# A change to a kernel

A Trainium2 kernel in raw Bass. Each change is traced through the code before it is run; then its result is given, and at the end why.

## The inputs

From the reference program:

~~~python
kernel_name = 'mk_gnn_resnorm_d2_gnn_r8_a703b8'
~~~

The reference program's inputs, by name, type and shape:

~~~text
x: float32 [6250, 160]
src: int32 [200000]
dst: int32 [200000]
edge_attr_16: float32 [200000, 16]
edge_attr_32: float32 [200000, 32]
edge_attr_4: float32 [200000, 4]
node_vec1: float32 [6250, 1]
L0_gnn_W1: float32 [64, 8, 64]
L0_gnn_W2: float32 [32, 8, 64]
L0_gnn_W3: float32 [64, 8, 32]
L0_gnn_W4: float32 [32, 8, 32]
L0_gnn_Wm: float32 [160, 160]
L0_gnn_bm: float32 [160]
L0_gnn_Wu: float32 [320, 160]
L0_gnn_bu: float32 [160]
L1_gnn_Wfc1: float32 [16, 64]
L1_gnn_Wfc2: float32 [64, 192]
L1_gnn_Wsc0: float32 [64, 64]
L1_gnn_Wsc1: float32 [32, 32]
L1_gnn_Wl1_0: float32 [64, 64]
L1_gnn_Wl1_1: float32 [32, 32]
L1_gnn_Wl2_s: float32 [96, 64]
L1_gnn_Wl2_v: float32 [96, 32]
L1_gnn_Wa: float32 [96, 1]
~~~

## The kernel

This version passes the check below. Parts that the changes do not touch are left out, as marked.

~~~python
import concourse.bass as bass
from concourse import mybir
from contextlib import ExitStack, nullcontext
import numpy as np
fp32 = mybir.dt.float32
bf16 = mybir.dt.bfloat16
i32 = mybir.dt.int32
ALU = mybir.AluOpType
ACT = mybir.ActivationFunctionType
AX = mybir.AxisListType
P = 128
N_NODES = 6250
# ... lines 13 to 64 left out
    def sb(n, s, d=fp32):
        return ctx.enter_context(nc.sbuf_tensor(f"{stage}{g.name}_{n}", s, d))
# ... lines 67 to 87 left out
        R.earlier = sb("earlier", [P, GROUPS, P], bf16)
# ... lines 89 to 129 left out
        last = nc.vector.tensor_tensor(
            tile[:, par, :, :], R.digits[:, d, bass.ds(step * GROUPS, GROUPS)].unsqueeze(2).broadcast_to([P, GROUPS, size]),
            C["iota"][:, 0:size].unsqueeze(1).broadcast_to([P, GROUPS, size]), ALU.is_equal)
# ... lines 133 to 138 left out
        last = nc.tensor.matmul(R.ps_h[:, q, :, :], hi, lo, start=start and q == 0, stop=stop and q == Q - 1)
# ... lines 140 to 191 left out
        first = done[0]
# ... lines 193 to 330 left out
def rank_scalar(nc, act, g, R, C, D, placing=True):
    def step(s, first):
# ... lines 333 to 335 left out
        nc.scalar.copy(R.hi_t[:, :, :], R.ps_t[:, :, :]).then_inc(R.s_hi_t_ready, 1)
        nc.scalar.copy(R.hi_t32[:, :, :], R.ps_t[:, :, :]).then_inc(R.s_hi_t_ready, 1)
# ... lines 338 to 408 left out
def load_attributes(engine, S, parts, t, r, size=CHUNK):
    for dram, at in parts:
# ... lines 411 to 425 left out
        at = bass.ds(c * CHUNK, CHUNK)
# ... lines 427 to 442 left out
def load_rank_constants(nc, ctx, sem, A, ident, ident16, iota, first, stage="", needed=None):
    G0, G1 = A["groupings"]
    def sb(n, s, d=fp32):
        return ctx.enter_context(nc.sbuf_tensor(stage + n, s, d))
# ... lines 447 to 476 left out
def gnn_kernel(nc, A, out, scratch):
    D0 = 160
    NS, NV = 64, 32
# ... lines 480 to 490 left out
    with outer:
# ... lines 492 to 497 left out
        sb = sb_in(outer)
# ... lines 499 to 516 left out
        msgs = nc.dram_tensor("messages", (TRASH + PAD_TILES * P, MSG), fp32, kind="Internal").ap()
# ... lines 518 to 520 left out
        with nc.cleanup_on_exit(), ExitStack() as ctx:
            sb, ps = sb_in(ctx), ps_in(ctx)
            def sem(n):
                return nc.alloc_semaphore(name=n)
            C = load_rank_constants(nc, ctx, sem, A, ident, ident16, iota, True)
            rel_t = sb("rel_t", [P, TILES, 4], mybir.dt.uint8)
            pos_f = sb("pos_f", [P, TILES])
            loc = sb("loc", [P, TILES], bf16)
            bucket = sb("bucket", [P, TILES], bf16)
            next_place = sb("next_place", [P, SRC_BUCKETS])
            base_i = sb("base_i", [1, EPOCHS], i32)
            neg_at = sb("neg_at", [P, TILES + 2 * EP], bf16)
# ... lines 533 to 539 stand in the diff
            quarter = sb("quarter", [P, 2])
            pad_place = sb("pad_place", [P, PAD_TILES])
            stage = sb("stage", [P, 2, EP, MSG])
            s_filled = sem("filled")
            s_w, s_set, s_nat = sem("w"), sem("set"), sem("nat")
            s_xw = [sem(f"xw{r}") for r in range(2)]
            attributes = A["edge_attr_32"].rearrange("p t w -> (p t) w").rearrange("(t i j) w -> i t (j w)", i=32, j=4)
            def load_nodes(sp, n, r):
                row = sp.value_load(base_i[0:1, bass.ds(n, 1)], min_val=0, max_val=NODE_ROWS - P)
                sp.dma_start(xw[:, r, :], A["x"][bass.ds(row, P), :]).then_inc(s_xw[r], 16)
# ... lines 550 to 555 left out
            with ExitStack() as pro:
# ... lines 557 to 569 left out
                first = sb("first", [P, BLOCKS])
# ... lines 571 to 573 left out
                one = sb("one", [P, 1])
                all_ones = sb("all_ones", [P, P])
                before = sb("before", [P, P])
# ... lines 577 to 603 left out
                with nc.Block() as block:
                    @block.sync
                    def _(sp):
                        flat_dst, flat_src = (A[n].rearrange("p t -> (p t)") for n in ("dst", "src"))
                        sp.wait_ge(s_blank, 2)
                        for tile, flat, s in ((src_t, flat_src, s_src_t), (dst_t, flat_dst, s_dst_t)):
                            sp.dma_start(tile[:, 0:FULL, :], flat[0:FULL * P * P].rearrange("(b p e) -> p b e", p=P, e=P)).then_inc(s, 16)
                            sp.dma_start(tile[0:REST, FULL, :], flat[FULL * P * P:].rearrange("(p e) -> p e", e=P)).then_inc(s, 16)
                        sp.dma_start(before[:, :], A["before"]).then_inc(s_made, 16)
                        sp.dma_start(pos_f[:, TILES - PAD_TILES:], A["pad_place"]).then_inc(s_made, 16)
                        sp.dma_start(group_no[:, :], A["group_no"]).then_inc(s_made, 16)
                        sp.dma_start(dst[:, :], A["dst"]).then_inc(s_dst, 16)
                        sp.dma_start(next_dst[:, :], A["next_dst"]).then_inc(s_next, 16)
                        sp.dma_start(first_i[:, :], flat_dst.rearrange("(o t e) -> o t e", o=1, e=P)[:, :, 0], allow_slow_non_contiguous=True).then_inc(s_first, 16)
# ... lines 618 to 624 stand in the diff
                        sp.dma_start(row_no[:, :], A["row_no"]).then_inc(s_set, 16)
                        sp.dma_start(pad_place[:, :], A["pad_place"]).then_inc(s_set, 16)
                        sp.wait_ge(s_base, 3)
                        for r in range(2):
                            load_nodes(sp, r, r)
                        sp.wait_ge(s_ends, 1)
                        sp.wait_ge(s_made, 16 * 9)
                        for k in range(0, SRC_BUCKETS, 2):
                            fill(sp, k)
                    @block.gpsimd
                    def _(pool):
                        nc.gpsimd.memset(src_t[:, FULL, :], 0).then_inc(s_blank, 1)
                        nc.gpsimd.memset(dst_t[:, FULL, :], 0).then_inc(s_blank, 1)
                        nc.gpsimd.memset(zeros[:, :], 0.0).then_inc(s_made, 16)
# ... lines 639 to 644 stand in the diff
                        nc.vector.memset(pos_f[:, 0:TILES - PAD_TILES], 0.0).then_inc(s_made, 16)
                        nc.vector.memset(neg_at[:, TILES:], 0.0).then_inc(s_made, 16)
                        dve.wait_ge(s_src_t, 32)
                        nc.vector.tensor_scalar(digit_t[:, :, :], src_t[:, :, :], 7, None, ALU.logical_shift_right).then_inc(s_digit, 1)
                        dve.wait_ge(s_digit, 1)
                        nc.vector.tensor_copy(bucket_t[:, :, :].rearrange("p b (j i) -> p b j i", j=4), digit_t[:, :, :].rearrange("p b (i j) -> p b j i", j=4)).then_inc(s_bucket_t, 1)
                        nc.vector.tensor_scalar(src_t[:, :, :], src_t[:, :, :], P - 1, None, ALU.bitwise_and).then_inc(s_digit, 1)
                        dve.wait_ge(s_digit, 2)
                        nc.vector.tensor_copy(local_t[:, :, :].rearrange("p b (j i) -> p b j i", j=4), src_t[:, :, :].rearrange("p b (i j) -> p b j i", j=4)).then_inc(s_local_t, 1)
# ... lines 654 to 761 left out
                    def _(act):
                        act.wait_ge(s_local_ps, 1)
                        nc.scalar.copy(loc[:, :], ps_x[:, :, :].rearrange("p a b -> p (a b)")[:, 0:TILES]).then_inc(s_local, 1)
                        for b in range(BLOCKS):
                            act.wait_ge(s_rel_ps, b + 1)
                            rows = P if b < FULL else REST
                            nc.scalar.copy(rel_t[:, b * P:b * P + rows, :].rearrange("p t j -> p j t"), ps_rel[:, b % 2, :, 0:rows]).then_inc(s_rel_t, 1)
                        for c in range(SPANS):
                            act.wait_ge(s_neg_ps, c + 1)
                            nc.scalar.copy(neg_at[:, c * SPANC:(c + 1) * SPANC], ps_w[:, 0:SPANC]).then_inc(s_neg_at, 1)
# ... lines 772 to 815 left out
                            if c:
                                pe.wait_ge(s_neg_at, c)
                            nc.tensor.matmul(ps_w[:, 0:SPANC], all_ones[0:1, :], neg_f[:, :, :].rearrange("o n k -> o (n k)")[:, c * SPANC:(c + 1) * SPANC],
                                             start=True, stop=True).then_inc(s_neg_ps, 1)
                        pe.wait_ge(s_ends, 1)
                        nc.tensor.matmul(ps_n[0:SRC_BUCKETS, 200:201], small[0:1, 5, :], one[0:1, :], start=True, stop=True).then_inc(s_end_ps, 1)
                        pe.wait_ge(s_past, 1)
                        nc.tensor.matmul(ps_n[0:1, 0:GROUPS_MAX], one[0:SRC_BUCKETS, :], past[0:SRC_BUCKETS, :], start=True, stop=True).then_inc(s_group_ps, 1)
# ... lines 824 to 830 stand in the diff
                masked = sb("masked", [P, EP * 4, 32])
                turned = sb("turned", [P, 2, 2, EP * P])
                eq = sb("eq2", [P, 2, SPANC], bf16)
                found = sb("found", [P, SPANC])
                place = sb("place", [P, 2, EP], i32)
                ps_y = [ps(f"ps_y{b}", [P, 512]) for b in range(3)]
                ps_m = [ps(f"ps_m{b}", [P, 512]) for b in range(4)]
                ps_at = ps("ps_at", [P, 512])
                s_blank_y = sem("blank_y")
                s_ones, s_eq, s_run, s_took, s_next = (sem(n) for n in ("ones2", "eq2", "run2", "took2", "next2"))
                s_fresh, s_kept = sem("fresh2"), sem("kept2")
                s_at, s_sel, s_xt_ps, s_y, s_ev = sem("at"), sem("sel"), sem("xt_ps"), sem("y"), sem("ev")
                s_mask, s_turn, s_attr = sem("mask"), sem("turn"), sem("attr")
# ... lines 844 to 849 stand in the diff
                one_row = spare[0][:, 0:P]
                row_q = spare[0][:, P:P + QUADS]
                node_q = spare[0][:, 1024:1024 + 4 * QUADS].bitcast(i32).rearrange("o (a q) -> o a q", q=QUADS)
                wide = spare[1][:, 0:3 * QUADS].rearrange("o (a q) -> o a q", q=QUADS)
                limit = spare[1][:, 2048:2048 + 2 * NODES_OUT].rearrange("o (a q) -> o a q", q=NODES_OUT)
                n_wide = spare[1][:, 2560:2564]
                s_src_q, s_dst_q, s_quad, s_flat_q, s_quad_ps, s_row_ps, s_wide = (sem(n) for n in ("src_q", "dst_q", "quad", "flat_q", "quad_ps", "row_ps", "wide"))
                s_tabs = sem("tabs")
# ... lines 858 to 862 left out
                F1, F2, F3, F4 = 512 ** -0.5 * h, 768 ** -0.5 * h, 512 ** -0.5 * h, 256 ** -0.5 * h
                S_, X_, Y_, Z_ = slice(NV, NV + NS), slice(0, NV), slice(NV + NS, P), slice(P, D0)
                BZ, BS, BX, BY = (slice(8 * b, 8 * b + 8) for b in range(4))
                with nc.Block() as block:
                    @block.sync
                    def _(sp):
                        sp.wait_ge(s_mask, 2)
                        load_attributes(sp, 1)
                        with sp.Fori(1, EPOCHS // 2) as t:
                            for r in range(2):
                                sp.wait_ge(s_xt_ps, t * 2 + (r - 1))
# ... lines 874 to 884 left out
                    def _(pool):
                        for r in range(2):
                            nc.gpsimd.memset(by_node[:, r, :, :], 0.0).then_inc(s_blank_y, 1)
                        def scatter(t, r, first=False):
# ... lines 889 to 894 left out
                            for g in range(PAIRS0):
                                pool.wait_ge(s_mev, n * PAIRS0 + (BANKS + g + 1))
# ... lines 897 to 909 left out
                    def _(dve):
# ... lines 911 to 918 left out
                        def places(t, at, key, fresh, s, lo, hi):
# ... lines 920 to 940 left out
                            cols = slice(SPANC, 2 * SPANC) if at is None else bass.ds(at, SPANC)
# ... lines 942 to 960 left out
                        def masks(t, r, first=False):
                            n = t * 2 + r
                            dve.wait_ge(s_nat, n * 64 + 64)
                            if not first:
                                dve.wait_ge(s_msg, n * PAIRS0)
# ... lines 966 to 968 left out
                            dve.wait_ge(s_at, n + 1)
                            at = ps_rel.unsqueeze(2).broadcast_to([P, EP * 4, 32])
                            for half in range(2):
                                if not first or half:
                                    dve.wait_ge(s_turn, n * 2 + half)
                                nc.vector.scalar_tensor_tensor(masked[:, :, :], at, quarter[:, half:half + 1], nat[:, :, :].rearrange("p t (j w) -> p (t j) w", w=32),
                                                               ALU.is_equal, ALU.mult).then_inc(s_mask, 1)
                                dve.wait_ge(s_mask, n * 2 + (half + 1))
# ... lines 977 to 983 stand in the diff
                            n = t * 2 + r
                            if not first:
                                dve.wait_ge(s_xt_ps, t * 2 + (r - 1))
                            at = neg_at[:, bass.ds(n * EP, EP)].unsqueeze(2).broadcast_to([P, EP, VW])
                            offset = iota[:, 0:VW].unsqueeze(1).broadcast_to([P, EP, VW])
                            nc.vector.scalar_tensor_tensor(sel[:, r, :].rearrange("p (k v) -> p k v", v=VW), at, node_no[:, 0:1], offset,
                                                           ALU.add, ALU.is_equal).then_inc(s_sel, 1)
                        def quad_tables():
# ... lines 992 to 998 left out
                            parts = ((slice(0, P), slice(0, QB)), (slice(0, QR), slice(QB, QB + 1)))
# ... lines 1000 to 1045 left out
                                    places(t, *span, *((FIRST_UNITS, UNITS) if r else (0, FIRST_UNITS)))
                        with dve.Fori(1, SPAN_PAIRS) as c:
                            pair(c, SPANC, c * UNITS, False, None)
                        with dve.Fori(1, SPANS - 1) as s:
                            pair(s * SPAN_PAIRS, (s + 1) * SPANC, 0, True, s)
                            with dve.Fori(1, SPAN_PAIRS) as c:
                                pair(s * SPAN_PAIRS + c, (s + 1) * SPANC, c * UNITS, False, None)
                        with dve.Fori((SPANS - 1) * SPAN_PAIRS, EPOCHS // 2) as t:
                            pair(t)
# ... lines 1055 to 1086 stand in the diff
                            if not first:
                                act.wait_ge(s_out[r], t * (16 * EP))
                            nc.scalar.copy(stage[:, r, :, D0 + 1], loc[:, bass.ds(n * EP, EP)]).then_inc(s_loc, 1)
# ... lines 1090 to 1117 stand in the diff
                            for r in range(2):
                                epoch(t, r, t)
                        with act.Fori((SPANS - 1) * SPAN_PAIRS, EPOCHS // 2 - 1) as t:
                            for r in range(2):
                                epoch(t, r, (SPANS - 1) * SPAN_PAIRS)
                        for r in range(2):
                            epoch(EPOCHS // 2 - 1, r, (SPANS - 1) * SPAN_PAIRS, last=True)
                        for c, table in enumerate((src_q, dst_q)):
                            for b in range(QB + 1):
                                rows = P if b < QB else QR
                                act.wait_ge(s_quad_ps, c * (QB + 1) + b + 1)
                                nc.scalar.copy(table[:, b * P:b * P + rows, :].rearrange("p j v -> p v j"),
# ... lines 1130 to 1142 stand in the diff
                        W12, W34 = slice(0, 512), slice(512, 768)
                        XS, XX, XY, XZ = slice(0, 64), slice(64, 96), slice(96, 128), slice(0, 32)
                        def step_a(n):
                            pe.wait_ge(s_ev, n * YEV + 2)
# ... lines 1147 to 1166 stand in the diff
                                                            by_attr[:, r, k, :, half], start=(half == 0), stop=(half == 1))
# ... lines 1168 to 1198 stand in the diff
                            for r in range(2):
                                epoch(t, r)
                        for r in range(2):
                            epoch(EPOCHS // 2 - 1, r, ahead=False)
                        pe.wait_ge(s_mev, EPOCHS * PAIRS0 + BANKS)
                        for c in range(2):
                            flat = by_node[:, c, :, :].rearrange("p c w -> p (c w)")[:, 0:4 * QUAD_EDGES].rearrange("p (b e) -> p b e", e=QUAD_EDGES)
                            for b in range(QB + 1):
                                rows = P if b < QB else QR
# ... lines 1208 to 1210 left out
                                for v in range(QUAD):
                                    last = nc.tensor.transpose(ps_m[b][:, v * P:v * P + rows], flat[0:rows, b, :].rearrange("p (e v) -> p v e", v=QUAD)[:, v, :],
# ... lines 1213 to 1232 left out
        with nc.cleanup_on_exit(), ExitStack() as ctx:
# ... lines 1234 to 1249 left out
            with nc.Block() as block:
# ... lines 1251 to 1275 left out
                def _(act):
# ... lines 1277 to 1281 left out
                    def copy(w, r):
                        act.wait_ge(s_tp, w + 1)
                        nc.scalar.copy(acc_a[:, bass.ds(w * P, P)], ps_ta[r][:, 0:P]).then_inc(s_ta, 1)
                    with act.Fori(0, MIDDLE // 2) as t:
                        for r in range(2):
                            copy(t * 2 + r, r)
                    act.wait_ge(s_wc_ps, 1)
                    nc.scalar.copy(wc_a[:, :], ps_g[0][:, 0:D0]).then_inc(s_wc, 1)
                    nc.scalar.copy(w_rest[64:REST, :], ps_g[1][0:NV + 1, 0:D0]).then_inc(s_wc, 1)
                    with act.Fori(MIDDLE // 2, NODE_TILES // 2) as t:
                        for r in range(2):
                            copy(t * 2 + r, r)
# ... lines 1294 to 1302 left out
                def _(dve):
# ... lines 1304 to 1329 left out
                    def copy(w, r):
                        dve.wait_ge(s_tp, w + 1)
                        nc.vector.tensor_copy(acc_b[:, bass.ds(w * P, P)], ps_tb[r][0:NV + 1, 0:P]).then_inc(s_tb, 1)
                    with dve.Fori(0, MIDDLE // 2) as t:
                        for r in range(2):
                            copy(t * 2 + r, r)
# ... lines 1336 to 1338 left out
                    with dve.Fori(MIDDLE // 2, NODE_TILES // 2) as t:
                        for r in range(2):
                            copy(t * 2 + r, r)
                @block.tensor
                def _(pe):
# ... lines 1344 to 1357 left out
                    def turn(w, r, first):
                        if not first:
                            pe.wait_ge(s_ta, w - 1)
                            pe.wait_ge(s_tb, w - 1)
                        nc.tensor.transpose(ps_ta[r][:, 0:P], acc[:, w, 0:P], ident[:, :])
                        nc.tensor.transpose(ps_tb[r][0:NV + 1, 0:P], acc[:, w, P:W1_], ident[:, :]).then_inc(s_tp, 1)
                    for w in range(NODE_TILES):
# ... lines 1365 to 1370 left out
                        turn(w, w % 2, w < 2)
# ... lines 1372 to 1416 left out
        with nc.cleanup_on_exit(), ExitStack() as ctx:
# ... lines 1418 to 1421 left out
            CX, CS, CY, CZ = 0, NV, NV + NS, P
            w_es = sb("w_es", [P, 8, P])
            w_ex = sb("w_ex", [P, 8, NV + NS])
            w_ey = sb("w_ey", [P, 8, NS + NV])
# ... lines 1426 to 1471 left out
            with nc.Block() as block:
                @block.sync
                def _(sp):
                    with sp.If(edges_out_of_order(sp) > 0):
# ... lines 1476 to 1484 left out
                        W1, W2, W3, W4 = (A[n] for n in ("W1", "W2", "W3", "W4"))
                        XS, XX, XY = slice(0, 64), slice(64, 96), slice(96, 128)
                        pieces = [(w_es[XS, :, CS:CS + NS], W1), (w_es[XX, :, CX:CX + NV], W4), (w_es[XY, :, CY:CY + NV], W4),
                                  (w_ex[XS, :, CX:CX + NV], W3), (w_ex[XX, :, CS:CS + NS], W2),
                                  (w_ey[XS, :, CY - CS:CY - CS + NV], W3), (w_ey[XY, :, 0:NS], W2)]
                        for half in range(2):
                            four = slice(4 * half, 4 * half + 4)
                            pieces += [(w_nz[32 * half:32 * half + 32, :, 0:NS], W2[:, four, :]),
                                       (w_nz[64 + 32 * half:96 + 32 * half, :, CZ - CS:CZ - CS + NV], W4[:, four, :]),
# ... lines 1494 to 1599 left out
                def _(act):
                    with act.If(edges_out_of_order(act) > 0):
                        rounds = rounds_of(act, 0)
                        def evacuate(t, h, g):
# ... lines 1604 to 1608 left out
                            rows = slice(g * VG * 8, (g + 1) * VG * 8)
                            nc.scalar.copy(za[:, h, :, rows].rearrange("p b (v m) -> p b v m", v=VG), ps_a[:, g % 2, :, 0:8 * 24].rearrange("p v (m b) -> p b v m", b=24)).then_inc(s_za, 1)
                            nc.scalar.copy(zb[:, h, :, :, rows], ps_b[:, g % 2, 0:2 * P].rearrange("p (s r b) -> p s b r", s=2, b=4)).then_inc(s_zb, 1)
                        def copy_out(k):
                            act.wait_ge(s_win, k + 1)
                            act.wait_ge(s_o_ps, k + 3)
                            nc.scalar.copy(o_sb[:, 0:D0 + 1], ps_o[:, 0:D0 + 1]).then_inc(s_o, 1)
# ... lines 1616 to 1637 left out
                def _(pe):
                    with pe.If(edges_out_of_order(pe) > 0):
                        rounds = rounds_of(pe, 0)
                        def sums(t, h, g):
# ... lines 1642 to 1654 left out
                            for v in range(VG):
                                for half in range(2):
                                    last = nc.tensor.matmul(ps_b[64 * half:64 * half + 64, g % 2, P + 32 * v:P + 32 * v + 32], xg[:, i, v, 0:NS],
                                                            op[:, v, :, 4 * half:4 * half + 4], start=False, stop=(v == VG - 1), tile_position=(0, 64 * half))
                            last.then_inc(s_z, 1)
                        def contract(k, h):
# ... lines 1661 to 1663 left out
                            for b in range(8):
                                nc.tensor.matmul(ps_o[:, CX:CX + P], za[:, h, b, :], w_es[:, b, :], start=(b == 0), stop=False)
                                nc.tensor.matmul(ps_o[:, CX:CX + NV + NS], za[:, h, 8 + b, :], w_ex[:, b, :], start=False, stop=False)
                                nc.tensor.matmul(ps_o[:, CS:CS + NS + NV], za[:, h, 16 + b, :], w_ey[:, b, :], start=False, stop=False)
# ... lines 1668 to 1699 left out
        with ExitStack() as ctx:
# ... lines 1701 to 1716 left out
            s_xt = [sem(f"xt{c}") for c in range(len(ENDS))]
            s_one, s_sum, s_u = (sem(n) for n in ("one", "sum", "u"))
# ... lines 1719 to 1721 left out
            PARTS = [slice(lo * P, hi * P) for lo, hi in zip((0,) + ENDS, ENDS)]
            def cols(i):
                return slice(i * P, i * P + P)
            with nc.Block() as block:
# ... lines 1726 to 1788 left out
                def _(act):
# ... lines 1790 to 1794 left out
                    def transposed(i):
# ... lines 1796 to 1798 left out
                        nc.scalar.copy(x1t[:, i % TB, :, :], ps_t[i % TB][:, 0:2 * P].rearrange("p (a n) -> p a n", a=2)).then_inc(s_x1t, 1)
# ... lines 1800 to 1848 left out
        with ExitStack() as ctx:
# ... lines 1850 to 1892 left out
            ps_m = ps("ps_m", [P, 2, 512])
# ... lines 1894 to 1902 left out
            s_gate, s_y, s_bn, s_var, s_std, s_rstd, s_x2 = (sem(n) for n in ("gate", "y", "bn", "var", "std", "rstd", "x2"))
# ... lines 1904 to 1913 left out
            with nc.Block() as block:
                @block.sync
                def _(sp):
# ... lines 1917 to 1926 left out
                    def load_base(i):
                        reached(sp, s_y, i)
# ... lines 1929 to 1942 left out
                    S_, V_, A_ = A["Wl2_s"], A["Wl2_v"], A["Wa"]
                    al = D0
                    pieces = [(wl2[0:64, C0, 0:64], S_[0:64, :]), (wl2[0:64, C0, al:al + 1], A_[0:64, :]),
                              (wl2[64:96, C0, 64:96], V_[64:96, :]), (wl2[96:128, C0, 96:128], V_[64:96, :]),
                              (wl2[0:64, CX, 64:96], V_[0:64, :]), (wl2[64:96, CX, 0:64], S_[64:96, :]), (wl2[64:96, CX, al:al + 1], A_[64:96, :]),
                              (wl2[0:64, CY, 96:128], V_[0:64, :]), (wl2[96:128, CY, 0:64], S_[64:96, :]), (wl2[96:128, CY, al:al + 1], A_[64:96, :]),
                              (wl2[0:64, CZ, 128:160], V_[0:64, :]),
                              (wl2[MORE:MORE + NV, CB0, 128:160], V_[64:96, :]), (wl2[P - 1:P, CB0, al + 1:al + 2], A["ident"][0:1, 0:1]),
                              (wl2[MORE:MORE + NV, CBZ, 0:64], S_[64:96, :]), (wl2[MORE:MORE + NV, CBZ, al:al + 1], A_[64:96, :]),
# ... lines 1952 to 1954 left out
                    def iteration(t, tile=None, stored=None, ahead=True):
                        for h in range(AHEAD):
                            if ahead:
# ... lines 1958 to 1968 left out
                    iteration(ROUNDS - 1, ROUNDS - 3, ROUNDS - 4, ahead=False)
# ... lines 1970 to 1993 left out
                def _(dve):
# ... lines 1995 to 2000 left out
                    nc.vector.memset(ps_m[:, :, :], 0.0).then_inc(s_clean, 1)
# ... lines 2002 to 2021 left out
                    def message(t, h, g):
                        i, k = h * 2 + g, t * AHEAD + h
                        dve.wait_ge(s_fg[i], (t + 1) * (16 * QUAD))
                        w = ps_w[:, g, :, :, :].rearrange("p v b w -> p (v b) w")
                        at = slice(g * QUAD, (g + 1) * QUAD)
                        for part, c in enumerate((0, 64)):
                            nc.vector.tensor_tensor(prod[:, h % 2, at, part, 0:NS], w[:, :, c:c + NS], fg[:, i, :, 0:NS], ALU.mult)
                        for part, c in enumerate((128, 160)):
                            last = nc.vector.tensor_tensor(prod[:, h % 2, at, part, NS:D0].rearrange("p v (i u) -> p v i u", u=NV),
                                                           w[:, :, c:c + NV].unsqueeze(2).broadcast_to([P, QUAD, 3, NV]),
                                                           fg[:, i, :, NS:D0].rearrange("p v (i u) -> p v i u", u=NV), ALU.mult)
                        last.then_inc(s_msg, 1)
                    def add(j, g):
                        slots = [dve.value_load(slot_q[0:1, c, bass.ds(j, 1)], min_val=0, max_val=SLOTS_E) for c in range(2)]
                        dve.sem_inc(s_begun, 1)
                        for c in range(2):
# ... lines 2038 to 2041 left out
                            nc.vector.scalar_tensor_tensor(at, ps_m[:, g, 0:W1_], split_q[:, c, bass.ds(j, 1)], at, ALU.mult, ALU.add).then_inc(s_add, 1)
# ... lines 2043 to 2048 left out
                    def finish(i):
# ... lines 2050 to 2059 left out
                        nc.vector.scalar_tensor_tensor(y[:, :], made[:, 0:D0], gate[:, 3:4], base[:, :], ALU.mult, ALU.add).then_inc(s_y, 1)
                        dve.wait_ge(s_y, i + 1)
# ... lines 2062 to 2071 left out
                    def iteration(t, tile=None, before=None, last=False):
                        for h in range(AHEAD):
# ... lines 2074 to 2076 left out
                            for g in range(2):
# ... lines 2078 to 2081 left out
                                message(t, h, g)
# ... lines 2083 to 2111 left out
                def _(act):
# ... lines 2113 to 2116 left out
                    def indices(t, h):
# ... lines 2118 to 2121 left out
                        nc.scalar.copy(index[:, h, :], src_q[:, bass.ds(k * 2, 2), :].rearrange("p j v -> p (j v)")).then_inc(s_index, 1)
                    def take(i, added):
# ... lines 2124 to 2126 left out
                        nc.scalar.copy(full[:, :, :], sums[:, bass.ds(slot, 4), :]).then_inc(s_full, 1)
                    def features(i, half):
                        for tile, c, at in ((ta, 4, 0), (tb, 2, 256)):
                            nc.scalar.copy(tile[:, :, 2 * half:2 * half + 2, :],
                                           ps_f[:, at:at + 64 * c].rearrange("p (q c n) -> p c q n", q=2, c=c)).then_inc(s_fc, 1)
                    def result(i):
                        reached(act, s_y, i)
                        nc.scalar.copy(made[:, :], ps_f[:, 0:OUT]).then_inc(s_fr, 1)
# ... lines 2135 to 2175 left out
                def _(pe):
# ... lines 2177 to 2182 left out
                    def edge_weights(k, par, g):
                        pe.wait_ge(s_hid, k + 1)
                        reached(pe, s_msg, (k - 1) * 2 + g + 1)
                        for b in range(2):
                            for half in range(2):
                                rows = slice(64 * half, 64 * half + 64)
# ... lines 2189 to 2191 left out
                    def node_sums(k, h, g, ones):
# ... lines 2193 to 2196 left out
                        for v in range(QUAD):
                            oh_sh = onehot_sh[:, h, g * QUAD + v, :, :].rearrange("p c m -> p (c m)")
                            for c in range(4):
                                strip = slice(32 * c, 32 * c + 32)
                                nc.tensor.matmul(ps_m[strip, g, 0:D0], oh_sh[:, strip], prod[:, h % 2, g * QUAD + place_of(v), 1 if c < 3 else 0, :],
                                                 start=(v == 0), stop=(c < 3 and v == QUAD - 1), tile_position=(0, 32 * c))
                        pe.wait_ge(s_hsum, k + 1)
                        return nc.tensor.matmul(ps_m[96:P, g, D0:W1_], hot_sum[:, h, g, :], counted[:, ones:ones + 1],
# ... lines 2205 to 2258 left out
        with ExitStack() as ctx:
# ... lines 2260 to 2267 left out
            same = sb("same", [P, G1.visits])
# ... lines 2269 to 2282 left out
            ps_m = ps("ps_m", [P, 2, 512])
# ... lines 2284 to 2308 left out
            with nc.Block() as block:
# ... lines 2310 to 2348 left out
                def _(dve):
                    with dve.If(edges_out_of_order(dve) > 0):
# ... lines 2351 to 2373 left out
                        def message(t, h, g, step, first):
                            i, k = h * GPB1 + g, t * AHEAD + h
                            if step == 0:
                                if g == 0 and not first:
                                    dve.wait_ge(s_m, (k - 1) * PAIRS)
                                dve.wait_ge(s_fg[h], (t + 1) * LOADED)
                                dve.wait_ge(s_wt, k * GPB1 + g + 1)
                            w = ps_w[:, g, :, :, :].rearrange("p v b w -> p (v b) w")
                            part, c = step % 2, (0, 64, 128, 160)[step]
                            to = prod[:, h % 2, g * VG:(g + 1) * VG, part, :]
                            if step < 2:
                                nc.vector.tensor_tensor(to[:, :, 0:NS], w[:, :, c:c + NS], fg[:, i, :, 0:NS], ALU.mult)
                            else:
                                last = nc.vector.tensor_tensor(to[:, :, NS:D0].rearrange("p v (i u) -> p v i u", u=NV),
                                                               w[:, :, c:c + NV].unsqueeze(2).broadcast_to([P, VG, 3, NV]),
                                                               fg[:, i, :, NS:D0].rearrange("p v (i u) -> p v i u", u=NV), ALU.mult)
                                if step == 3:
                                    last.then_inc(s_msg, 1)
                        def running(k, par, at, first=False):
# ... lines 2393 to 2401 left out
                            nc.vector.scalar_tensor_tensor(run[:, par, at, :], before, same[:, bass.ds(no, 1)],
                                                           ps_m[:, at // 2 % 2, v * W1_:(v + 1) * W1_], ALU.mult, ALU.add).then_inc(s_run, 1)
                        def batch(t, h, first=0, last=False, begin=False):
                            k = t * AHEAD + h
                            par = h % 2
                            for step in range(4):
                                message(t, h, 0, step, first >= 2)
                                if first < 2:
                                    running(k - 2, par, VG + step, first >= 1)
                            for step in range(4):
                                message(t, h, 1, step, first >= 2)
# ... lines 2413 to 2431 left out
                def _(act):
                    with act.If(edges_out_of_order(act) > 0):
                        rounds = rounds_of(act, 1)
                        def copy_scalars(t, h, first=False):
# ... lines 2436 to 2438 left out
                            nc.scalar.copy(scal[:, :, :], rec[:, h, :, 0:16]).then_inc(s_scal, 1)
                        def copy_transposed(k, first=False):
# ... lines 2441 to 2443 left out
                            nc.scalar.copy(scal_t[:, :], ps_t[:, 0:P]).then_inc(s_scal_t, 1)
# ... lines 2445 to 2485 left out
                def _(pe):
                    with pe.If(edges_out_of_order(pe) > 0):
# ... lines 2488 to 2502 left out
                        def edge_weights(k, par, g, first=False):
# ... lines 2504 to 2507 left out
                            for b in range(2):
                                for half in range(2):
                                    rows = slice(64 * half, 64 * half + 64)
# ... lines 2511 to 2513 left out
                        def node_sums(k, h, j, first=False):
# ... lines 2515 to 2521 left out
                            bank = ps_m[:, j % 2, :]
                            for v in range(2):
                                at = 2 * j + v
                                oh_sh = onehot_sh[:, h, at, :, :].rearrange("p c m -> p (c m)")
                                for c in range(4):
                                    strip = slice(32 * c, 32 * c + 32)
                                    nc.tensor.matmul(bank[strip, v * W1_:v * W1_ + D0], oh_sh[:, strip], prod[:, par, at, 1 if c < 3 else 0, :],
                                                     start=(v == 0), stop=False, tile_position=(0, 32 * c))
                            for v in range(2):
                                for c in range(4):
                                    strip = slice(32 * c, 32 * c + 32)
# ... lines 2533 to 2563 left out
        with ExitStack() as ctx:
# ... lines 2565 to 2591 left out
            s_last = sem("last")
            s_y, s_bn, s_var, s_std, s_rstd, s_x2 = (sem(n) for n in ("y", "bn", "var", "std", "rstd", "x2"))
# ... lines 2594 to 2614 left out
            with nc.Block() as block:
                @block.sync
                def _(sp):
                    with sp.If(edges_out_of_order(sp) > 0):
                        sp.dma_start(first_visit[:, :], scratch["tables1"]["vb"][0:BUCKETS + 1].rearrange("(o b) -> o b", o=1)).then_inc(s_first, 16)
                        sp.wait_ge(s_zero, 1)
                        S_, V_, A_ = A["Wl2_s"], A["Wl2_v"], A["Wa"]
                        al = D0
                        pieces = [(wl2[0:64, C0, 0:64], S_[0:64, :]), (wl2[0:64, C0, al:al + 1], A_[0:64, :]),
                                  (wl2[64:96, C0, 64:96], V_[64:96, :]), (wl2[96:128, C0, 96:128], V_[64:96, :]),
                                  (wl2[0:64, CX, 64:96], V_[0:64, :]), (wl2[64:96, CX, 0:64], S_[64:96, :]), (wl2[64:96, CX, al:al + 1], A_[64:96, :]),
                                  (wl2[0:64, CY, 96:128], V_[0:64, :]), (wl2[96:128, CY, 0:64], S_[64:96, :]), (wl2[96:128, CY, al:al + 1], A_[64:96, :]),
                                  (wl2[0:64, CZ, 128:160], V_[0:64, :]),
                                  (wl2[MORE:MORE + NV, CB0, 128:160], V_[64:96, :]), (wl2[P - 1:P, CB0, al + 1:al + 2], A["ident"][0:1, 0:1]),
                                  (wl2[MORE:MORE + NV, CBZ, 0:64], S_[64:96, :]), (wl2[MORE:MORE + NV, CBZ, al:al + 1], A_[64:96, :]),
# ... lines 2630 to 2639 left out
                def _(dve):
                    with dve.If(edges_out_of_order(dve) > 0):
# ... lines 2642 to 2647 left out
                        def finish(t, r, first):
# ... lines 2649 to 2660 left out
                            nc.vector.scalar_tensor_tensor(y[:, r, :], ps_o[r][:, 0:D0], c[:, 3:4], base[:, r, :], ALU.mult, ALU.add).then_inc(s_y, 1)
                            dve.wait_ge(s_y, i + 1)
# ... lines 2663 to 2687 left out
                def _(act):
                    with act.If(edges_out_of_order(act) > 0):
                        def features(i, r, first):
# ... lines 2691 to 2693 left out
                            for dst_t, src_t in ((ta, ps_ta), (tb, ps_tb)):
                                nc.scalar.copy(dst_t[:, r, :, :, :], src_t[r][:, :].rearrange("p (q c n) -> p c q n", q=4, c=4)).then_inc(s_ta, 1)
# ... lines 2696 to 2698 left out
                        def load_base(i, r, first=False):
                            if not first:
                                act.wait_ge(s_y, i - 1)
# ... lines 2702 to 2725 left out
                def _(pe):
                    with pe.If(edges_out_of_order(pe) > 0):
# ... lines 2728 to 2738 left out
                        def products(i, r, first):
                            if not first:
                                pe.wait_ge(s_y, i - 1)
# ... lines 2742 to 2763 left out
def kernel(**inputs):
# ... lines 2765 to 2777 left out
    arrays = {
# ... lines 2779 to 2790 left out
        **{n: a["L0_gnn_" + n] for n in ("W1", "W2", "W3", "W4")},
# ... lines 2792 to 2814 left out
    for n, v in arrays.items():
        v = np.ascontiguousarray(v)
        given["in_" + n] = v
        A[n] = nc.dram_tensor("in_" + n, v.shape, my.dt.from_np(v.dtype), kind="ExternalInput").ap()
# ... lines 2819 to 2832 left out
~~~

## The check

Each version is built for the chip and then run in the instruction-level simulator with its race detector on. The run must end, and the outputs must be finite and agree with the reference within bounds. A version can fail by a data race, a semaphore race, a deadlock, NaN or inf, wrong values, a read of memory that it has not written, or a refusal by the build. The simulator fills memory that was never written with NaN and refuses most reads of bytes that still belong to an earlier tile. The race detector takes semaphore waits and drains, with what follows from them, as order. Queue order serves between TensorE's matmuls and transposes, except in the row-tile case below; on another engine it does not order a compute instruction's write after an earlier compute instruction's read, whatever the distance. It also counts as data races, when nothing orders them, two engines on one PSUM bank and 32-partition quadrant, reads included; two matmuls from different row tiles of one tiling mode into one bank and quadrant; and two Pool instructions in which different Q7 cores both read or both write the same 16 partitions, the cores being counted from each operand's start partition. A wait on an engine's compute instruction covers its earlier compute instructions. Most reads of SBUF or PSUM bytes last written under another tensor's name are refused, padding included.

## Change 1, to the kernel above

~~~diff
--- before.py
+++ after.py
@@ -533,7 +533,8 @@
             zeros = sb("zeros", [P, GROUP_ROWS // P * MSG])
             xw = sb("xw", [P, 2, D0])
             w_xy = sb("w_xy", [P, 768])
-            w_z = sb("w_z", [NV, 768])
+            w_z = sb("w_z", [2 * NV, 768])
+            xz = sb("xz", [2 * NV, P])
             nat = sb("nat", [P, EP, 4 * 32])
             node_no = sb("node_no", [P, 1])
             row_no = sb("row_no", [P, 1])
@@ -618,7 +619,7 @@
                         load_attributes(sp, 0)
                         W1, W2, W3, W4 = (A[n].rearrange("a b c -> a (b c)") for n in ("W1", "W2", "W3", "W4"))
                         for tile, dram in ((w_xy[0:64, 0:512], W1), (w_xy[0:64, 512:768], W3), (w_xy[64:96, 0:512], W2), (w_xy[64:96, 512:768], W4),
-                                           (w_xy[96:128, 0:512], W2), (w_xy[96:128, 512:768], W4), (w_z[:, 0:512], W2), (w_z[:, 512:768], W4)):
+                                           (w_xy[96:128, 0:512], W2), (w_xy[96:128, 512:768], W4), (w_z[0:NV, 0:512], W2), (w_z[0:NV, 512:768], W4)):
                             sp.dma_start(tile, dram).then_inc(s_w, 16)
                         sp.dma_start(quarter[:, :], A["quarter"]).then_inc(s_set, 16)
                         sp.dma_start(node_no[:, :], A["node_no"]).then_inc(s_set, 16)
@@ -639,6 +640,8 @@
                         nc.gpsimd.memset(stage[:, :, :, :], 1.0)
                     @block.vector
                     def _(dve):
+                        nc.vector.memset(w_z[NV:2 * NV, :], 0.0)
+                        nc.vector.memset(xz[NV:2 * NV, :], 0.0)
                         nc.vector.memset(ones16[:, :], 1.0).then_inc(s_made, 16)
                         nc.vector.memset(one[:, :], 1.0).then_inc(s_made, 16)
                         nc.vector.memset(all_ones[:, :], 1.0).then_inc(s_made, 16)
@@ -824,7 +827,6 @@
             with ExitStack() as main:
                 sb, ps = sb_in(main), ps_in(main)
                 xt = sb("xt", [P, P])
-                xz = sb("xz", [NV, P])
                 sel = sb("sel", [P, 2, P])
                 by_node = sb("by_node", [P, 2, D0, 32])
                 by_attr = sb("by_attr", [P, 2, EP, D0, 2])
@@ -844,6 +846,8 @@
                 s_msg, s_mev, s_loc, s_place = sem("msg"), sem("mev"), sem("loc"), sem("place")
                 s_out = [sem(f"out{r}") for r in range(2)]
                 BANKS = len(ps_m)
+                ps_xt = ps_m[0][:, 2 * D0:2 * D0 + P]
+                ps_xz = ps_m[1][0:NV, 2 * D0:2 * D0 + P]
                 PAIRS0 = EP // 2
                 YEV = 12
                 spare = [by_node[0:1, r, :, :].rearrange("o c w -> o (c w)")[:, QUAD * QUAD_EDGES:] for r in range(2)]
@@ -977,7 +981,7 @@
                                 nc.vector.transpose(turned[:, r, half, :], masked[:, :, :].rearrange("p t w -> p (t w)")).then_inc(s_turn, 1)
                         def products(t, r):
                             n = t * 2 + r
-                            for c, ready in ((S_, 8), (X_, YEV), (slice(NV + NS, D0), YEV)):
+                            for c, ready in ((S_, 6), (X_, YEV), (slice(NV + NS, D0), YEV)):
                                 dve.wait_ge(s_ev, n * YEV + ready)
                                 nc.vector.transpose(by_attr[:, r, :, c, :].rearrange("p k c h -> p c k h"), by_node[:, r, c, :]).then_inc(s_attr, 1)
                         def select(t, r, first=False):
@@ -1055,32 +1059,34 @@
                         quad_tables()
                     @block.scalar
                     def _(act):
-                        def turn(n):
-                            act.wait_ge(s_xt_ps, n + 1)
-                            nc.scalar.copy(xt[:, :].rearrange("p (q n) -> p q n", q=4), ps_y[2][:, 0:P].rearrange("p (n q) -> p q n", q=4)).then_inc(s_ev, 1)
-                            nc.scalar.copy(xz[:, :].rearrange("p (q n) -> p q n", q=4), ps_y[2][0:NV, P:2 * P].rearrange("p (n q) -> p q n", q=4)).then_inc(s_ev, 1)
+                        def turn_xt():
+                            nc.scalar.copy(xt[:, :].rearrange("p (q n) -> p q n", q=4), ps_xt.rearrange("p (n q) -> p q n", q=4)).then_inc(s_ev, 1)
+                        def turn_xz():
+                            nc.scalar.copy(xz[0:NV, :].rearrange("p (q n) -> p q n", q=4), ps_xz.rearrange("p (n q) -> p q n", q=4)).then_inc(s_ev, 1)
                         def keep(r, bank, at, size, c, b, factor):
                             nc.scalar.activation(by_node[:, r, c, b], bank[:, at:at + size].rearrange("p (b c) -> p c b", b=8), ACT.Copy, scale=factor).then_inc(s_ev, 1)
                         def keep_a(n, r, first=False):
-                            act.wait_ge(s_y, n * 3 + 1)
+                            act.wait_ge(s_y, n * 2 + 1)
                             if not first:
                                 act.wait_ge(s_attr, n * 3 - 3)
                             keep(r, ps_y[0], 0, 512, S_, BS, F1)
                             keep(r, ps_y[1], 0, 512, S_, BX, F2)
                             keep(r, ps_y[2], 0, 512, S_, BY, F2)
-                        def keep_b(n, r):
-                            act.wait_ge(s_y, n * 3 + 2)
+                        def keep_bc(n, r):
+                            act.wait_ge(s_y, n * 2 + 2)
                             keep(r, ps_y[0], 0, 512, S_, BZ, F2)
                             keep(r, ps_y[1], 0, 256, X_, BS, F4)
                             keep(r, ps_y[2], 0, 256, Y_, BS, F4)
-                        def keep_c(n, r):
-                            act.wait_ge(s_y, n * 3 + 3)
-                            keep(r, ps_y[0], 0, 256, X_, BX, F3)
-                            keep(r, ps_y[0], 0, 256, Y_, BY, F3)
-                            keep(r, ps_y[0], 0, 256, Z_, BZ, F3)
-                            keep(r, ps_y[0], 256, 256, Z_, BS, F4)
-                        def message(n, r, g):
+                            keep(r, ps_y[1], 256, 256, X_, BX, F3)
+                            keep(r, ps_y[1], 256, 256, Y_, BY, F3)
+                            keep(r, ps_y[1], 256, 256, Z_, BZ, F3)
+                            keep(r, ps_y[2], 256, 256, Z_, BS, F4)
+                        def message(n, r, g, ahead):
                             act.wait_ge(s_msg, n * PAIRS0 + (PAIRS0 + g + 1))
+                            if g == 0 and ahead:
+                                turn_xt()
+                            if g == 1 and ahead:
+                                turn_xz()
                             nc.scalar.copy(stage[:, r, 2 * g:2 * g + 2, 0:D0], ps_m[g % BANKS][:, 0:2 * D0].rearrange("p (k c) -> p k c", k=2)).then_inc(s_mev, 1)
                         def epoch(t, r, counted, first=False, last=False):
                             n = t * 2 + r
@@ -1090,28 +1096,21 @@
                             if counted is not None:
                                 act.wait_ge(s_kept, counted)
                             nc.scalar.copy(place[:, r, :], pos_f[:, bass.ds(n * EP, EP)]).then_inc(s_place, 1)
-                            message(n, r, 0)
-                            if not last:
-                                turn(n + 2)
-                            message(n, r, 1)
-                            message(n, r, 2)
+                            for g in range(4):
+                                message(n, r, g, not last)
                             if not last:
                                 keep_a(n + 2, r)
-                            message(n, r, 3)
-                            message(n, r, 4)
+                            for g in range(4, PAIRS0):
+                                message(n, r, g, not last)
                             if not last:
-                                keep_b(n + 2, r)
-                            message(n, r, 5)
-                            message(n, r, 6)
-                            if not last:
-                                keep_c(n + 2, r)
-                            message(n, r, 7)
+                                keep_bc(n + 2, r)
                         for r in range(2):
-                            turn(r)
+                            act.wait_ge(s_xt_ps, r + 1)
+                            turn_xt()
+                            turn_xz()
                             act.wait_ge(s_blank_y, r + 1)
                             keep_a(r, r, True)
-                            keep_b(r, r)
-                            keep_c(r, r)
+                            keep_bc(r, r)
                         for r in range(2):
                             epoch(0, r, None, first=True)
                         with act.Fori(1, (SPANS - 1) * SPAN_PAIRS) as t:
@@ -1130,13 +1129,12 @@
                                                ps_m[b][:, :].rearrange("p (v j) -> p v j", v=QUAD)[:, :, 0:rows]).then_inc(s_tabs, 1)
                     @block.tensor
                     def _(pe):
-                        def turn(t, r, first=False):
+                        def turn_xt(t, r):
                             pe.wait_ge(s_xw[r], t * 16 + 16)
                             pe.wait_ge(s_sel, t * 2 + (r + 1))
-                            if not first:
-                                pe.wait_ge(s_ev, (t * 2 + r) * YEV - 4)
-                            nc.tensor.matmul(ps_y[2][:, 0:P], xw[:, r, 0:P], sel[:, r, :], start=True, stop=True)
-                            nc.tensor.matmul(ps_y[2][0:NV, P:2 * P], xw[:, r, P:D0], sel[:, r, :], start=True, stop=True).then_inc(s_xt_ps, 1)
+                            nc.tensor.matmul(ps_xt, xw[:, r, 0:P], sel[:, r, :], start=True, stop=True)
+                        def turn_xz(r):
+                            nc.tensor.matmul(ps_xz, xw[:, r, P:D0], sel[:, r, :], start=True, stop=True).then_inc(s_xt_ps, 1)
                         def product(bank, at, rows, cols, source, weights):
                             return nc.tensor.matmul(bank[:, at:at + cols.stop - cols.start], source[rows, :], weights[rows, cols], start=True, stop=True,
                                                     tile_position=(rows.start, 0))
@@ -1147,20 +1145,23 @@
                             product(ps_y[0], 0, XS, W12, xt, w_xy)
                             product(ps_y[1], 0, XX, W12, xt, w_xy)
                             product(ps_y[2], 0, XY, W12, xt, w_xy).then_inc(s_y, 1)
-                        def step_b(n):
+                        def step_bc(n):
                             pe.wait_ge(s_ev, n * YEV + 5)
                             product(ps_y[0], 0, XZ, W12, xz, w_z)
                             product(ps_y[1], 0, XX, W34, xt, w_xy)
-                            product(ps_y[2], 0, XY, W34, xt, w_xy).then_inc(s_y, 1)
-                        def step_c(n):
-                            pe.wait_ge(s_ev, n * YEV + 8)
-                            product(ps_y[0], 0, XS, W34, xt, w_xy)
-                            product(ps_y[0], 256, XZ, W34, xz, w_z).then_inc(s_y, 1)
-                        def messages(n, r, g):
+                            product(ps_y[2], 0, XY, W34, xt, w_xy)
+                            product(ps_y[1], 256, XS, W34, xt, w_xy)
+                            product(ps_y[2], 256, XS, W34, xz, w_z).then_inc(s_y, 1)
+                        def messages(t, r, g, ahead):
+                            n = t * 2 + r
                             if g == 0:
                                 pe.wait_ge(s_attr, n * 3 + 3)
                                 pe.wait_ge(s_turn, n * 2 + 2)
                             pe.wait_ge(s_mev, n * PAIRS0 + (g + 1))
+                            if g == 0 and ahead:
+                                turn_xt(t + 1, r)
+                            if g == 1 and ahead:
+                                turn_xz(r)
                             for k in (2 * g, 2 * g + 1):
                                 for half in range(2):
                                     last = nc.tensor.matmul(ps_m[g % BANKS][:, k % 2 * D0:k % 2 * D0 + D0], turned[:, r, half, k * P:(k + 1) * P],
@@ -1168,31 +1169,23 @@
                             last.then_inc(s_msg, 1)
                         def epoch(t, r, ahead=True):
                             n = t * 2 + r
-                            if ahead:
-                                turn(t + 1, r)
-                            messages(n, r, 0)
-                            messages(n, r, 1)
+                            for g in range(4):
+                                messages(t, r, g, ahead)
                             if ahead:
                                 step_a(n + 2)
-                            messages(n, r, 2)
-                            messages(n, r, 3)
+                            for g in range(4, PAIRS0):
+                                messages(t, r, g, ahead)
                             if ahead:
-                                step_b(n + 2)
-                            messages(n, r, 4)
-                            messages(n, r, 5)
-                            if ahead:
-                                step_c(n + 2)
-                            messages(n, r, 6)
-                            messages(n, r, 7)
+                                step_bc(n + 2)
                         pe.sem_inc(s_mev, BANKS)
                         pe.sem_inc(s_msg, PAIRS0)
                         for r in range(2):
-                            turn(0, r, r == 0)
+                            turn_xt(0, r)
+                            turn_xz(r)
                             if r == 0:
                                 pe.wait_ge(s_w, 16 * 8)
                             step_a(r)
-                            step_b(r)
-                            step_c(r)
+                            step_bc(r)
                         for r in range(2):
                             epoch(0, r)
                         with pe.Fori(1, EPOCHS // 2 - 1) as t:
~~~

### Trace

1. The diff, in order.
 - `w_z` grows from 32 to 64 partitions. `xz` becomes `[64, P]` and moves from `main` to the enclosing `ctx`.
 - The weight DMAs for `w_z` now name rows `0:NV`.
 - Two DVE memsets zero rows 32 to 63 of `w_z` and `xz`, with no increment.
 - `ps_xt` is `ps_m[0]` columns 320:448. `ps_xz` is `ps_m[1]` rows 0:32, same columns.
 - `products` waits for 6 instead of 8 for `S_`.
 - ACT: `turn` is split, `keep_b` and `keep_c` merge, `s_y` counts 2 per epoch, and the turns go into `message` 0 and 1.
 - PE: `turn` is split, `step_b` and `step_c` merge, and the turns go into `messages` 0 and 1.

2. New rows. The last product is `product(ps_y[2], 256, XS, W34, xz, w_z)`, which reads partitions 0:64 of both operands. Who fills 32:64? The DVE memsets do, in the prologue block. ACT writes `xz[0:NV, :]` and DMAs write `w_z[0:NV]`, disjoint partitions. Eight DMAs still raise `s_w`, so `wait_ge(s_w, 16 * 8)` holds. The memsets carry no increment, but the next DVE instruction raises `s_made`, and waits on that cover earlier DVE work. The reader is in the next Block, as it is for the unsignalled `memset(stage...)`. Zero times zero adds nothing, so the product equals the 32-row one. `xz` keeps one name through both blocks. Its earlier lifetime adds 512 bytes per partition to the prologue; no total can be formed.

3. `s_ev` arithmetic. Per epoch: xt 1, xz 2, `keep_a` 3 to 5, `keep_bc` 6 to 12, so `YEV = 12` stands. `S_` is written by BS, BX, BY (3, 4, 5) and BZ (6), and ready = 6 covers all four. `X_` is BS at 7 and BX at 9; Y and Z finish by 12. Each matches its wait.

4. `s_y`: `step_a` gives 1 and `step_bc` 1. For n = 0, `keep_a` waits 1 and `keep_bc` 2; for n = 1, 3 and 4. In epoch n ACT serves n + 2: for n = 0, 5 and 6. The counts agree.

5. Bank contents. The old `step_c` put W3 in `ps_y[0][0:256]` and the z product in `ps_y[0][256:512]`. Now W3 is in `ps_y[1][256:512]`, read for BX, BY and BZ with F3, and z is in `ps_y[2][256:512]`, read for `Z_, BS` with F4. Factors and destinations are unchanged.

6. Does a bank receive matmuls from clashing row tiles? `ps_y[1]` gets XX (32 rows at 64), then XS (64 rows at 0). `ps_y[2]` gets XY (32 rows at 96), then XS on the padded `xz` (64 rows at 0). Each pair is of different tiling modes, 32-row and 64-row, and the check counts different row tiles of one mode. With a 32-row `xz` the second pair would have shared a mode; the padding prevents it. Columns 0:256 and 256:512 are disjoint. Each product has `start=True` and no later accumulation, so the second clear of written bits loses no data, as the Trainium skill's PSUM page describes: the bits are cleared, not the data.

7. The turns inside `ps_m`. `ps_xt` shares bank 0 with messages 0 and 4. PE for g = 0 waits `s_mev >= n*8 + 1`; with 4 preset, message n*8 - 4 has been copied, the last ACT read of bank 0. For n = 0 the preset satisfies it at once. Is the prologue read by ACT still open then? `step_a(1)` waited `s_ev >= 14`, so both turns of r = 1 were copied. Between r = 0 and r = 1, `step_a(0)` waited for 2, closing the gap left by the removed `s_ev` wait.
 After `turn_xt`, messages write columns 0:320, each k opening with `start` at half 0 and adding at half 1. The turn precedes them, so no open group is cut.

8. ACT's read of `ps_xt` follows `wait_ge(s_msg, n*8 + 9)`, raised by the last message matmul of g = 0, later on PE than `turn_xt`; the Trainium skill's TensorE page says MATMULs complete in program order. PE writes bank 0 next at g = 4 after `s_mev >= n*8 + 5`, raised by message 0's copy, which follows `turn_xt` on ACT. Bank 1 is the same with g = 1 and 5. For the last two epochs both sides skip the turns.

9. Overwrites of `xt` and `xz`. In epoch n ACT writes them for n + 2; PE last read them in `step_bc(n+1)`. ACT has already passed `keep_bc(n+1)`, whose `s_y` wait is on that step's last matmul. In the prologue `keep_bc(0)` precedes the turn for r = 1.
 `ps_y` overwrites: `step_a(n+2)` waits `(n+2)*12 + 2`, past every keep of n + 1; `step_bc` waits +5, past `keep_a`. `by_node` is guarded by `s_attr >= n*3 - 3` as before.

10. Deadlock, epoch n. PE: g0 with xt, g1 with xz, g2, g3, `step_a(n+2)`, g4 to g7, `step_bc(n+2)`. ACT: messages 0 to 3 with turns, `keep_a`, 4 to 7, `keep_bc`. `step_a` needs ACT's message 1, which needs PE's g1. g4 needs message 0. `keep_a` needs `step_a`; `step_bc` needs `keep_a`. No cycle.

11. Does the later turn stall DVE or SP? PE's turn for n + 2 now also follows `s_attr >= n*3 + 3` and `s_turn >= n*2 + 2`. `select` for n + 2 waits `s_xt_ps >= n + 1`, raised by turn(n) in epoch n - 2. `products(n)` needs keeps finished in ACT's epoch n - 2. `masks(n)` needs `s_msg >= n*8`, which with the preset of 8 means epochs through n - 2. None needs turn(n + 2). SP's loop waits for `n - 1`, turn(n - 2), before its load. The order inside DVE's `pair` is left out, so that part rests on these waits.

12. `s_xt_ps` is raised by the xz matmul, after the xt one, so overwrites of `xw` and `sel` still follow both readers. The quad transposes come after `s_mev` reaches its final value.

13. No fault is found. The riskiest new access is `ps_xt` in the message bank; `wait_ge(s_mev, n * PAIRS0 + (g + 1))` closes it, with ACT's turn placed before the message copy. The left-out `pair` body keeps some doubt about a stall. The forecast is a pass.

Verdict before the run: it passes the check (chance of passing: 88 in 100).

### Result

The version passed the check. It also gave the right result on a Trainium2 chip.

## Why change 1 passed

A near version failed with a data race:

~~~text
RaceCondition: Serialization hazard (Pool instruction with Q7 core 2 writing SBUF partitions 32-47 then Pool instruction with Q7 core 0 writing SBUF partitions 32-47): the earlier instruction is Pool instruction #8 and engine Pool is only synchronized with Pool instructions through #4 when the current instruction issues; two Q7 cores both reading, or both writing, the same 16 SBUF partitions at the same time can corrupt data and hang the Pool engine (seen on trn2 hardware). Make the Pool engine wait for the earlier instruction's completion before it issues the current one.
Earlier instruction:
[cut]
~~~

From that version to this one:

~~~diff
--- before.py
+++ after.py
@@ -639,8 +639,8 @@
                         nc.gpsimd.memset(zeros[:, :], 0.0).then_inc(s_made, 16)
                         nc.gpsimd.memset(stage[:, :, :, :], 1.0)
-                        nc.gpsimd.memset(w_z[NV:2 * NV, :], 0.0)
-                        nc.gpsimd.memset(xz[NV:2 * NV, :], 0.0)
                     @block.vector
                     def _(dve):
+                        nc.vector.memset(w_z[NV:2 * NV, :], 0.0)
+                        nc.vector.memset(xz[NV:2 * NV, :], 0.0)
                         nc.vector.memset(ones16[:, :], 1.0).then_inc(s_made, 16)
                         nc.vector.memset(one[:, :], 1.0).then_inc(s_made, 16)
~~~

The 64-row product `product(ps_y[2], 256, XS, W34, xz, w_z)` reads rows 32 to 63 of both operands, which the change fills with zeros. The change is most easily broken by the engine that writes those zeros. `nc.vector.memset(w_z[NV:2 * NV, :], 0.0)` and the matching `xz` memset sit on VectorE, which has no Q7 cores.

In the near version they sat on Pool, right after `nc.gpsimd.memset(stage[:, :, :, :], 1.0)`. That write starts at partition 0, so core 2 covers partitions 32-47. A write starting at 32 puts core 0 there. The message names exactly those cores and that range, with Pool synchronized only through #4 and the earlier instruction being #8. The printed part does not name the pair; `stage` followed by `w_z` is likely. The two tensors differ, so this is no data overlap.

The deciding rule is in the message: Pool must wait for the earlier instruction before another core writes the same 16 partitions. The GPSIMD page supports the missing order, since consecutive Pool instructions are no barrier between cores. The printed Pool memsets that remain, `stage` among them, all start at partition 0, so each core keeps its own partitions. The near version on a chip: not run.

The trace in hindsight. The forecast was right. Step 2 decided it for the padding: the VectorE memsets fill rows 32 to 63, and the DMAs and the ACT copy write only `0:NV`. Step 6 rightly gave the padding's purpose: a 32-row `xz` tile at row 0 would meet the 32-row XY tile at row 96 in `ps_y[2]`. 

The trace never asked what the start partition 32 would mean on Pool, the near version's fault. Step 11 rested on the printed waits alone, since the order inside `pair` is left out. The passing run settles that stall doubt for the simulated schedule, and one chip run gave the right result.

To carry over. When a change adds a memset of a partition slice that does not start at 0, check which engine issues it: on Pool the cores are counted from the slice's start, so it needs a wait or a drain, or what follows from them, after an earlier Pool write whose other cores cover those partitions.
